# A change to a kernel

A Trainium2 kernel in raw Bass. Each change is traced through the code before it is run; then its result is given, and at the end why.

## The inputs

From the reference program:

~~~python
kernel_name = 'mk_flamingo_gated_d2_seqx_r2_4098f0'
~~~

The reference program's inputs, by name, type and shape:

~~~text
x: float32 [8, 100, 512]
ctx_1024: float32 [8, 722, 512]
mask_Bx1xSxS2_ik0: int32 [8, 1, 100, 722]
g_xattn: float32 [2]
g_ffn: float32 [2]
L0_xattn_w_q: float32 [512, 512]
L0_xattn_b_q: float32 [512]
L0_xattn_w_k: float32 [512, 512]
L0_xattn_b_k: float32 [512]
L0_xattn_w_v: float32 [512, 512]
L0_xattn_b_v: float32 [512]
L0_xattn_w_out: float32 [512, 512]
L0_xattn_b_out: float32 [512]
L0_ffn_gate_w: float32 [512, 64]
L0_ffn_shared_gate_w: float32 [512, 1]
L0_ffn_shared_gate_up_w: float32 [512, 2048]
L0_ffn_shared_down_w: float32 [1024, 512]
L0_ffn_expert_gate_up_w: float32 [64, 512, 512]
L0_ffn_expert_down_w: float32 [64, 256, 512]
L1_xattn_Wq: float32 [512, 512]
L1_xattn_bq: float32 [512]
L1_xattn_Wk: float32 [512, 512]
L1_xattn_bk: float32 [512]
L1_xattn_Wv: float32 [512, 512]
L1_xattn_bv: float32 [512]
L1_xattn_Wo: float32 [512, 512]
L1_xattn_bo: float32 [512]
L1_ffn_gate_w: float32 [512, 8]
L1_ffn_gate_b: float32 [8]
L1_ffn_sh_w1: float32 [512, 2048]
L1_ffn_sh_b1: float32 [2048]
L1_ffn_sh_w2: float32 [2048, 512]
L1_ffn_sh_b2: float32 [512]
L1_ffn_ew1: float32 [8, 512, 2048]
L1_ffn_eb1: float32 [8, 2048]
L1_ffn_ew2: float32 [8, 2048, 512]
L1_ffn_eb2: float32 [8, 512]
~~~

## The kernel

This version passes the check below. Parts that the changes do not touch are left out, as marked.

~~~python
import numpy as np
import concourse.bass as bass
from concourse import mybir
from contextlib import ExitStack
F32 = mybir.dt.float32
F32R = mybir.dt.float32r
I32 = mybir.dt.int32
U32 = mybir.dt.uint32
ALU = mybir.AluOpType
ACT = mybir.ActivationFunctionType
AX = mybir.AxisListType
P = 128
B, S, D = 8, 100, 512
SK = 722
H, DH = 16, 32
DC = D // P
HPC = P // DH
T = B * S
# ... lines 19 to 26 left out
E0, K0, CAP, I0, IS0 = 64, 8, 256, 256, 1024
E1, K1, I1 = 8, 2, 2048
TILES0 = (T * K0 + E0 * P) // P
# ... lines 30 to 36 left out
RING = 6
# ... lines 38 to 41 left out
PARTS = ((0, 0), (0, 1), (1, 0))
# ... lines 43 to 63 left out
def layer_norm(nc, env, loads, inputs=None):
    with ExitStack() as cx:
        def sb(n, s):
            return cx.enter_context(nc.sbuf_tensor(env.name(n), s, F32))
        def sem(n):
            return env.semaphore(n)
# ... lines 70 to 81 left out
        with nc.Block() as block:
# ... lines 83 to 107 left out
            def _(act):
# ... lines 109 to 113 left out
                for t in range(B):
                    act.wait_ge(turned, t + 1)
                    act.activation(xnT[:, :, t * S:(t + 1) * S], pT[t % 2][:, :, :], ACT.Copy).then_inc(copied, 1)
# ... lines 117 to 128 left out
            def _(sp):
                if inputs:
                    x_rows, g_attention, g_ffn = inputs
                    sp.dma_start(env.gate[:, 0:2], g_attention.broadcast_to([P, 2])).then_inc(gate_in, 16)
                    sp.dma_start(env.gate[:, 2:4], g_ffn.broadcast_to([P, 2])).then_inc(gate_in, 16)
# ... lines 134 to 137 left out
def attention(nc, env, layer, masked, w_q, b_q, w_k, b_k, w_v, b_v, w_o, b_o):
    with ExitStack() as cx:
        def sb(n, s, dt=F32):
            return cx.enter_context(nc.sbuf_tensor(env.name(n), s, dt))
        def sem(n):
            return env.semaphore(n)
# ... lines 144 to 150 left out
        NS = len(SPLIT)
        high_ready, low_ready = sem("high_ready"), sem("low_ready")
        with ExitStack() as cq:
# ... lines 154 to 172 left out
            with nc.Block() as block:
                @block.sync
                def _(sp):
                    if ahead:
                        sp.dma_start(bq[:, :], b_q).then_inc(wq_in, 16)
                    sp.dma_start(bo[:, :], b_o.broadcast_to([S, D])).then_inc(bo_in, 16)
# ... lines 179 to 210 left out
                def _(dve):
                    dve.wait_ge(wq_in, 16 if ahead else 32)
                    for n in range(2 * DC):
# ... lines 214 to 221 left out
                        if not ahead and 4 <= n < 4 + NS:
                            k0, k1 = SPLIT[n - 4]
                            dve.wait_ge(high_ready, n - 3)
                            dve.tensor_tensor(ctx[1][:, :, k0:k1], first_raw[:, :, k0:k1],
                                              ctx[0][:, :, k0:k1].bitcast(F32), ALU.subtract).then_inc(low_ready, 1)
                if not ahead:
                    @block.scalar
                    def _(act):
                        for n, (raw_w, w) in enumerate(((wk_raw, wk), (wv_raw, wv))):
                            act.wait_ge(kv_in[n], 16)
                            act.activation(w[0][:, :, :], raw_w[:, :, :], ACT.Copy).then_inc(high_done, 1)
# ... lines 233 to 240 left out
        qb = [[sb(f"qb{p}{part}", [P, DC, S], F32R) for part in ("_high", "_low")] for p in range(2)]
# ... lines 242 to 357 left out
        def split_high(act, part):
            k0, k1 = SPLIT[part]
            act.activation(ctx[0][:, :, k0:k1], raw[:, :, k0:k1], ACT.Copy).then_inc(high_ready, 1)
        def split_low(dve, b, part):
            k0, k1 = SPLIT[part]
            dve.wait_ge(high_ready, b * NS + part + 1)
            dve.tensor_tensor(ctx[1][:, :, k0:k1], raw[:, :, k0:k1], ctx[0][:, :, k0:k1].bitcast(F32), ALU.subtract)\
                .then_inc(low_ready, 1)
# ... lines 366 to 368 left out
        with nc.Block() as block:
            @block.sync
            def _(sp):
                if masked:
                    sp.dma_start(madd[0][:, :].bitcast(I32), env.mask[0]).then_inc(mask_in[0], 16)
                sp.dma_start(raw, env.ctxT[1]).then_inc(ctx_in, 16)
                if masked:
                    sp.dma_start(madd[1][:, :].bitcast(I32), env.mask[1]).then_inc(mask_in[1], 16)
# ... lines 377 to 389 left out
                for t in range(B):
                    sp.wait_ge(xn_done, t + 1)
                    sp.dma_start(env.xn_rows[t * S:(t + 1) * S, :], xn[:, t, :]).then_inc(env.rows_out, 16)
            @block.gpsimd
            def _(pool):
# ... lines 395 to 397 left out
                def prepare(b, p, turn):
# ... lines 399 to 411 left out
                    pool.tensor_tensor(low, src, high.bitcast(F32), ALU.subtract).then_inc(q_ready, 1)
# ... lines 413 to 543 left out
            def _(dve):
# ... lines 545 to 562 left out
                def segments_apart(b, g):
# ... lines 564 to 567 left out
                    dve.tensor_tensor(apart[:, g, :, :], least[:, g, :].unsqueeze(1).broadcast_to([S, 2, HPC]),
                                      less_max[:, g, :, :], ALU.subtract).then_inc(apart_done, 1)
# ... lines 570 to 589 left out
                def layer_norm_of(t0, t1):
                    part = 1 if t0 else 0
# ... lines 592 to 597 left out
                    dve.wait_ge(var_done, t1 + part)
                    dve.tensor_scalar(stats[:, t0:t1, 0], mv[:, t0:t1, 1], EPS, None, ALU.add).then_inc(var_done, 1)
                    dve.wait_ge(std_done, part + 1)
                    dve.reciprocal(rstd[:, t0:t1], std[:, t0:t1]).then_inc(rstd_done, 1)
                    dve.wait_ge(rstd_done, part + 1)
                    for t in range(t0, t1):
                        dve.tensor_scalar(xn[:, t, :], x[:, t, :], mv[:, t, 0:1], rstd[:, t:t + 1],
                                          ALU.subtract, ALU.mult).then_inc(xn_done, 1)
# ... lines 606 to 699 left out
            def _(act):
                def turned(b, g, j):
                    act.wait_ge(pv_mm, b * NG + g + 1)
                    for half in range(2):
                        act.wait_ge(t_mm, 2 * (b * H + g * HPC + j) + half + 1)
                        act.activation(pTs[:, g % 2, j, 3 * half:3 * half + 3, :].rearrange("k c q -> k (c q)"),
                                       pt[:, half, 0:3 * S], ACT.Copy).then_inc(t_out, 1)
# ... lines 707 to 722 left out
                def next_high(b, part):
                    act.wait_ge(ctx_in, b * 16)
                    act.wait_ge(piece_mm, b * NPIECE + (PIECES.index(LAST_READER[part]) + 1 - NPIECE))
# ... lines 726 to 793 left out
                def roots(t0, t1, part):
                    act.wait_ge(var_done, t1 + part + 1)
                    act.activation(std[:, t0:t1], stats[:, t0:t1, 0], ACT.Sqrt).then_inc(std_done, 1)
                roots(0, B - 1, 0)
                for t in range(B):
# ... lines 799 to 801 left out
                    act.activation(xnT[:, :, t * S:(t + 1) * S],
                                   ps[t % HPC][:, 0:DC * S].rearrange("p (c q) -> p c q", c=DC), ACT.Copy).then_inc(xn_copied, 1)
def dense_and_route(nc, env, layer, E, K, gate_b, b_up, w_down, b_down):
    swiglu = layer == 0
# ... lines 806 to 808 left out
    with ExitStack() as cx:
        def sb(n, s, dt=F32):
            return cx.enter_context(nc.sbuf_tensor(env.name(n), s, dt))
        def sem(n):
            return env.semaphore(n)
        def pb(n, s):
            return cx.enter_context(nc.psum_tensor(env.name(n), s, F32))
        xnT, acc, wg, wu = env.xnT, env.acc_tiles, env.wg, env.wu
        UPW = 2 * IS0 if swiglu else I1
        def before_it(*shapes, dt=F32R):
            with ExitStack() as later:
                return [later.enter_context(nc.sbuf_tensor(env.name("after"), s, dt)) for s in shapes]
# ... lines 821 to 839 left out
        ones, before = sb("ones", [P, P]), sb("before", [P, P])
# ... lines 841 to 843 left out
        NS = slots // P
# ... lines 845 to 862 left out
                second, *env.xg_first = [later.enter_context(nc.sbuf_tensor(env.name("after"), s, dt)) for s, dt in (
                    ([P, K, 3, NS], F32R), ([P, D], F32), ([P, D], F32))]
# ... lines 865 to 872 left out
        if not swiglu:
            table = unused[0:NS, :, :]
        slot_at = sb("slot_at", [P, G, K], I32 if swiglu else U32)
        gate_in, up_in, small_in = env.gate_in, env.up_in, sem("small_in")
        NM = 2 if swiglu else 1
# ... lines 878 to 880 left out
        xs, ws = env.xs, [env.ws[0:2], [env.ws[2], sb("ws1_low", [P, DC, NM, P], F32R)]]
        x_high, x_low, w_high, w_low = sem("x_high"), sem("x_low"), sem("w_high"), sem("w_low")
# ... lines 883 to 887 left out
        NT = TILES0 if swiglu else TILES1 + AHEAD1
# ... lines 889 to 899 left out
        texp, tcount = sb("texp", [1, NT]), sb("tcount", [1, 1])
# ... lines 901 to 918 left out
        env.x_in = [sem(f"x_in{p}") for p in range(2 if swiglu else 1)]
        shapes_ready, rows_back, env.sum_begun = sem("shapes_ready"), sem("rows_back"), sem("sum_begun")
# ... lines 921 to 930 left out
        with nc.Block() as block:
            @block.sync
            def _(sp):
                if not swiglu:
                    sp.dma_start(b1[:, :], b_up).then_inc(small_in, 16)
                    sp.dma_start(gb[:, :], gate_b.broadcast_to([P, E])).then_inc(small_in, 16)
                    sp.dma_start(rowb[:, :], b_down.broadcast_to([P, D])).then_inc(small_in, 16)
# ... lines 938 to 944 left out
                if not swiglu:
                    sp.wait_ge(env.rows_out, 16 * B)
# ... lines 947 to 950 left out
                if NDH > 1:
                    sp.wait_ge(w_low, FC)
# ... lines 953 to 970 left out
                if swiglu:
                    sp.wait_ge(up_mm, NP_)
                    for n in range(RING):
                        sp.dma_start(env.ring[:, n, :, :], env.w_expert[n]).then_inc(env.ring_in[n], 16)
                for t in range(G):
                    begin_sum(t)
                sp.wait_ge(env.rows_out, 16 * B)
            @block.gpsimd
            def _(pool):
# ... lines 980 to 1012 left out
                pool.iota(tile_i[:, :], pattern=[[1, NT]], base=0, channel_multiplier=0).then_inc(const_done, 1)
                def split_low(f):
                    pool.wait_ge(w_high, f + 1)
                    pool.sem_inc(passed, 1)
                    pool.tensor_tensor(ws[f % 2][1][:, :, :, :], wu_by_chunk[:, :, :, f * P:(f + 1) * P],
                                       ws[f % 2][0][:, :, :, :].bitcast(F32), ALU.subtract).then_inc(w_low, 1)
                    pool.wait_ge(w_low, f + 1)
                    pool.sem_inc(passed, 1)
# ... lines 1021 to 1054 left out
                if swiglu:
# ... lines 1056 to 1063 left out
                    pool.wait_ge(env.rows_out, 16 * B)
# ... lines 1065 to 1079 left out
                if not swiglu:
                    pool.wait_ge(env.rows_out, 16 * B)
# ... lines 1082 to 1086 left out
            def _(pe):
# ... lines 1088 to 1098 left out
                for n in range(NP_):
# ... lines 1100 to 1117 left out
                    if f < LOWS_BY_POOL:
                        pe.wait_ge(w_low, f + 1)
# ... lines 1120 to 1168 left out
            def _(act):
                act.wait_ge(up_in, 16)
                def split_high(f):
                    if f >= 2:
                        act.wait_ge(up_mm, 2 * f - 2)
                    act.activation(ws[f % 2][0][:, :, :, :], wu_by_chunk[:, :, :, f * P:(f + 1) * P], ACT.Copy)\
                        .then_inc(w_high, 1)
                split_high(0)
                for half in range(2):
                    at = slice(half * TH, (half + 1) * TH)
                    act.activation(xs[0][:, :, at], xnT[:, :, at], ACT.Copy).then_inc(x_high, 1)
                    act.wait_ge(logit_rows, half + 1)
                    act.activation(logitT[:, at], pg[half][0:EX, 0:TH], ACT.Copy).then_inc(logit_rows_out, 1)
# ... lines 1182 to 1186 left out
                def high_of_hidden(n):
                    f, at = n // 2, slice(n % 2 * TH, (n % 2 + 1) * TH)
                    act.wait_ge(up_out, n + 1)
                    act.activation(hidden_high(f)[:, at], hT[:, f, at], ACT.Copy).then_inc(down_high, 1)
# ... lines 1191 to 1196 left out
                for n in range(NP_):
                    f, half = n // 2, n % 2
                    act.wait_ge(up_mm, n + 1)
                    if swiglu:
# ... lines 1201 to 1205 left out
                        act.activation(up[n % 2][:, :], pu[n % 2][:, 0:TH], ACT.Copy).then_inc(up_out, 1)
                    else:
# ... lines 1208 to 1214 left out
                        if n == NP_ - 4:
                            act.wait_ge(w_low, FC)
# ... lines 1217 to 1229 left out
                if swiglu:
                    act.wait_ge(sig_ready, 1)
                    act.wait_ge(env.rows_out, 16 * B)
# ... lines 1233 to 1245 left out
            def _(dve):
                steps = [0]
                def link(ins):
                    steps[0] += 1
                    ins.then_inc(route_step, 1)
                    dve.wait_ge(route_step, steps[0])
                def over_experts(a):
                    return a.unsqueeze(2).broadcast_to([P, G, E])
                for half in range(2):
                    at = slice(half * TH, (half + 1) * TH)
                    dve.wait_ge(x_high, half + 1)
# ... lines 1257 to 1289 left out
                part, n, at = eq[:, :, :, :].rearrange("s t k e -> s t (k e)"), K, 0
                while n > 1:
# ... lines 1292 to 1295 left out
                    part, at = half_sum, at + G * n * E
# ... lines 1297 to 1333 left out
                if swiglu:
# ... lines 1335 to 1341 left out
                    dve.tensor_tensor(weight_low[:, :, :], weight[:, :, :], weight_high[:, :, :].bitcast(F32),
                                      ALU.subtract).then_inc(slots_ready, 1)
# ... lines 1344 to 1347 left out
                if swiglu:
                    for n in range(BY_POOL, NP_):
                        f, half = n // 2, n % 2
                        if half == 0 and f + 1 < FC:
                            late = f + 1
                            dve.wait_ge(w_high, late + 1)
# ... lines 1354 to 1360 left out
                else:
# ... lines 1362 to 1365 left out
                    def low_of_hidden(n, count):
                        f, at = n // 2, slice(n % 2 * TH, (n % 2 + 1) * TH)
                        dve.wait_ge(down_high, count)
                        dve.tensor_tensor(hidden_low[:, f, at], hT[:, f, at], hidden_high(f)[:, at].bitcast(F32), ALU.subtract)\
                            .then_inc(down_low, 1)
                    def low_of_weights(hf, m, count):
                        dve.wait_ge(down_high, count)
                        for f in (2 * m, 2 * m + 1):
                            last = dve.tensor_tensor(down_low_of[hf][:, f, :], wd[hf][:, f, :],
                                                     down_high_of(hf, f).bitcast(F32), ALU.subtract)
# ... lines 1376 to 1381 left out
                def look_up(r):
                    link(dve.tensor_tensor(by_tile[:, :, :],
                                           tile_n[:, r:r + NR].unsqueeze(2).broadcast_to([1, NR, E]),
                                           ends[0:1, :].unsqueeze(1).broadcast_to([1, NR, E]), ALU.is_ge))
                    link(dve.tensor_reduce(texp[:, r:r + NR], by_tile[:, :, :], AX.X, ALU.add))
                def tile_tables():
# ... lines 1388 to 1393 stand in the diff
                        link(dve.tensor_tensor(by_turn, texp[:, :].unsqueeze(2).broadcast_to([1, NT, turns]),
                                               ring_n[:, :].unsqueeze(1).broadcast_to([1, NT, turns]), ALU.is_ge))
                        link(dve.tensor_reduce(turn_of[:, :], by_turn, AX.X, ALU.add))
# ... lines 1397 to 1402 stand in the diff
                    link(dve.tensor_reduce(tcount[:, :], texp[:, 0:NT // step], AX.X, ALU.add))
                    link(dve.tensor_copy(env.tile_count[:, 0:1], tcount[:, :]))
                    link(dve.tensor_scalar(tcount[:, :], tcount[:, :], -1.0, None, ALU.add))
                    link(dve.tensor_copy(env.tile_count[:, 1:2], tcount[:, :]))
                    link(dve.tensor_copy(env.tile_ends[:, 0:E], ends[0:1, :]))
                def slot_ones(t):
                    if t >= 2:
                        dve.wait_ge(slot_mm, t - 1)
                    dve.tensor_tensor(at_row[t % 2][:, :, :], row_n[:, :].unsqueeze(1).broadcast_to([P, K, P]),
                                      slot_row[:, t, :].unsqueeze(2).broadcast_to([P, K, P]), ALU.is_equal)\
                        .then_inc(row_done, 1)
                    dve.tensor_tensor(at_tile[t % 2][:, :, 1, :], column_n[:, :].unsqueeze(1).broadcast_to([P, K, NS]),
                                      slot_tile[:, t, :].unsqueeze(2).broadcast_to([P, K, NS]), ALU.is_equal)\
# ... lines 1416 to 1423 left out
                for n in range(NDH * G):
# ... lines 1425 to 1448 left out
                    if n < NT // NR:
# ... lines 1450 to 1452 left out
                    if n == NT // NR:
# ... lines 1454 to 1463 left out
def experts_swiglu(nc, env, w_expert):
    with ExitStack() as cx:
        def sb(n, s, dt=F32):
            return cx.enter_context(nc.sbuf_tensor(env.name(n), s, dt))
        def sem(n):
            return env.semaphore(n)
        def pb(n, s):
            return cx.enter_context(nc.psum_tensor(env.name(n), s, F32))
        ident = env.ident
        FI = I0 // P
        ring = env.ring
# ... lines 1475 to 1485 stand in the diff
        ring_in, w_ready = env.ring_in, sem("w_ready")
        x_in = env.x_in
        added, sum_at_ready = [sem(f"added{p}") for p in range(2)], sem("sum_at_ready")
        index_ready, passed = sem("index_ready"), sem("passed")
        x_mm, x_ready, gu_mm, silu_done, h_ready = sem("x_mm"), sem("x_ready"), sem("gu_mm"), sem("silu_done"), sem("h_ready")
        h_mm, hT_ready, d_mm, y_ready = sem("h_mm"), sem("hT_ready"), sem("d_mm"), sem("y_ready")
        x_clear = sem("x_clear")
        raw_in, rest_in = [sem(f"raw_in{n}") for n in range(3)], sem("rest_in")
        ctx_high, w_high, ahead_low = sem("ctx_high"), sem("w_high"), sem("ahead_low")
        env.early_banks = [pb(f"pk{n}", [P, 512]) for n in range(EARLY)]
        def last_pair_of(engine):
# ... lines 1497 to 1502 stand in the diff
                def load(e, n):
                    sp.dma_start(ring[:, n, :, :], w_expert[bass.ds(e, 1), :, :, :].rearrange("a p c n -> (a p) c n"))\
                        .then_inc(ring_in[n], 16)
                def arrived(n, turn):
                    sp.wait_ge(ring_in[n], turn * 16 + 16)
                    sp.sem_inc(w_ready, 1)
                def replace(turn, n):
                    ahead = n + 2
                    arrived(ahead % RING, turn - 1 + ahead // RING)
                    e = turn * RING + (n - RING)
                    at = slice(e, e + 1) if isinstance(e, int) else bass.ds(e, 1)
                    ended = sp.value_load(env.tile_ends[0:1, at], min_val=1, max_val=TILES0)
                    sp.wait_ge(d_mm, ended)
                    load(turn * RING + n, n)
                for n in range(2):
                    arrived(n, 0)
                turns, rest = E0 // RING, E0 % RING
                with sp.Fori(1, turns) as turn:
                    for n in range(RING):
                        replace(turn, n)
                for n in range(rest):
                    replace(turns, n)
                for e in range(E0 - RING + 2, E0):
                    arrived(e % RING, e // RING)
# ... lines 1527 to 1532 stand in the diff
            @block.gpsimd
            def _(pool):
                n_pairs = pairs_of(pool)
                for p in range(2):
                    pool.memset(xg[p][:, :], 0.0).then_inc(x_clear, 1)
                pool.wait_ge(x_clear, 2)
                def fetch(t, p):
                    at = slice(t, t + 1) if isinstance(t, int) else bass.ds(t, 1)
# ... lines 1541 to 1543 left out
                    pool.indirect_dma_start(
                        out=xg[p][:, :], out_offset=None, in_=env.xn_rows[:, :],
                        in_offset=bass.IndirectOffsetOnAxis(ap=index_now[p][:, 0:1], axis=0),
                        bounds_check=T - 1, oob_is_err=False).then_inc(x_in[p], 16)
                def fetch_next(i, p):
                    pool.wait_ge(x_mm, i * 2 + (p - 1))
# ... lines 1550 to 1554 left out
                def add_rows(i, p, first=False):
                    t = i * 2 + p
                    at = slice(t, t + 1) if isinstance(t, int) else bass.ds(t, 1)
# ... lines 1558 to 1565 left out
                    pool.indirect_dma_start(
                        out=env.moe_sum[p][:, :], in_=y[p][:, :], in_offset=None, compute_op=ALU.add,
                        out_offset=bass.IndirectOffsetOnAxis(ap=sum_at[p][:, 0:1], axis=0),
# ... lines 1569 to 1588 left out
                    pool.wait_ge(x_in[p], n_pairs * 16 + 16)
                    pool.sem_inc(passed, 1)
            @block.tensor
            def _(pe):
                n_pairs = pairs_of(pe)
                def rows_turned(p, arrived, rows=xg):
                    pe.wait_ge(x_in[p], arrived)
# ... lines 1596 to 1616 stand in the diff
                    for f in range(FI):
# ... lines 1618 to 1624 stand in the diff
                        last = pe.matmul(pd[p][:, :], hT[p][:, f, :], wdn[f], start=f == 0, stop=f == FI - 1)
                    last.then_inc(d_mm, 1)
                def tile(t, i, p, first):
                    gate_up(t, p, lambda: None if first else hidden_turned(t - 1, 1 - p))
                    rows_turned(1 - p, (i + p) * 16 + 16, env.xg_first if first else xg)
                    if not first:
# ... lines 1631 to 1643 left out
            def _(act):
                n_pairs = pairs_of(act)
                act.sem_inc(y_ready, 2)
                def row_out(t, i, p, first=False):
                    act.wait_ge(d_mm, t + 1)
                    if not first:
                        act.wait_ge(added[p], i * 16)
                    at = slice(t, t + 1) if isinstance(t, int) else bass.ds(t, 1)
                    act.activation(y[p][:, :], pd[p][:, :], ACT.Copy, scale=env.slot_weight[:, at]).then_inc(y_ready, 1)
# ... lines 1653 to 1669 stand in the diff
                    act.activation(env.mid_first[0][:, :, k0:k1], env.raw_ahead[2][:, :, k0:k1], ACT.Copy)\
# ... lines 1671 to 1685 stand in the diff
                def hidden_out(t, p):
                    dve.wait_ge(h_mm, t + 1)
                    dve.tensor_copy(hT[p][:, :, :], ph[:, 0:FI, :]).then_inc(hT_ready, 1)
# ... lines 1689 to 1697 stand in the diff
                    tile(i * 2, 0, False)
                    tile(i * 2 + 1, 1, False)
                hidden_out(n_pairs * 2 - 1, 1)
                for n, (k0, k1) in enumerate(SPLIT):
                    dve.wait_ge(ctx_high, n + 1)
                    dve.tensor_tensor(env.mid_first[1][:, :, k0:k1], env.raw_ahead[2][:, :, k0:k1],
                                      env.mid_first[0][:, :, k0:k1].bitcast(F32), ALU.subtract).then_inc(ahead_low, 1)
                for n in range(2):
                    dve.wait_ge(w_high, n + 1)
                    dve.tensor_tensor(env.wide_first[2 * n + 1][:, :, :], env.raw_ahead[n][:, :, :],
                                      env.wide_first[2 * n][:, :, :].bitcast(F32), ALU.subtract).then_inc(ahead_low, 1)
def experts_gelu(nc, env, w_chunks, b_up, b_down):
    with ExitStack() as cx:
        def sb(n, s, dt=F32):
            return cx.enter_context(nc.sbuf_tensor(env.name(n), s, dt))
        def sem(n):
            return env.semaphore(n)
        def pb(n, s):
            return cx.enter_context(nc.psum_tensor(env.name(n), s, F32))
        ident = env.ident
        NQ = I1 // 512
# ... lines 1719 to 1724 left out
        xT = [sb(f"xT{part}", [P, DC, P], F32R) for part in ("_high", "_low")]
        WS, WS_DOWN = (0, 1, 2, 1), {1: 0, 2: 2}
        ws = [[sb(f"ws{n}{part}", [P, 4, 512], F32R) for part in ("_high", "_low")] for n in range(3)]
        x_high = sem("x_high")
        w_high, w_low = [sem(f"w_high{q}") for q in range(NQ)], [sem(f"w_low{q}") for q in range(NQ)]
# ... lines 1730 to 1732 left out
        hs = [sb(f"hs{part}", [P, 2, FQ, P], F32R) for part in ("_high", "_low")]
# ... lines 1734 to 1736 left out
        px = pb("px", [P, DC, P])
# ... lines 1738 to 1744 left out
        x_mm, x_ready, biased, h_ready = sem("x_mm"), sem("x_ready"), sem("biased"), sem("h_ready")
# ... lines 1746 to 1754 left out
        with nc.Block() as block:
# ... lines 1756 to 1778 left out
            def _(pool):
                n_tiles = tiles_of(pool)
                def fetch(t):
# ... lines 1782 to 1785 left out
                    pool.indirect_dma_start(
                        out=xg[:, :], out_offset=None, in_=env.xn_rows[:, :],
                        in_offset=bass.IndirectOffsetOnAxis(ap=index_now[:, 0:1], axis=0)).then_inc(x_in, 16)
# ... lines 1789 to 1802 left out
                def fetch_next(t):
                    pool.wait_ge(x_mm, t)
# ... lines 1805 to 1819 left out
            def _(pe):
                n_tiles = tiles_of(pe)
                pe.sem_inc(down_mm, NQ)
                def rows_turned(t):
# ... lines 1824 to 1826 left out
                    last.then_inc(x_mm, 1)
                rows_turned(0)
                with pe.Fori(0, n_tiles) as t:
                    e = expert_of(pe, t)
                    def up(q):
                        pe.wait_ge(w_low[q], t + 2)
# ... lines 1833 to 1863 left out
                    pe.wait_ge(x_ready, t + 1)
# ... lines 1865 to 1878 left out
            def _(act):
                n_tiles = tiles_of(act)
                def split_high(t, q, e):
                    act.wait_ge(w_in[q], e * 16 + 16)
                    act.activation(ws[WS[q]][0][:, :, :], w[q][:, :, :], ACT.Copy).then_inc(w_high[q], 1)
                def split_down_high(t, q, e):
                    act.wait_ge(w_in[NQ + q], e * 16 + 16)
                    act.activation(ws[WS_DOWN[q]][0][:, :, :], w[NQ + q][:, :, :], ACT.Copy).then_inc(d_high[q], 1)
                def x_high_out(t):
                    act.wait_ge(x_mm, t + 1)
                    act.activation(xT[0][:, :, :], px[:, :, :], ACT.Copy).then_inc(x_high, 1)
# ... lines 1890 to 1893 left out
                with act.Fori(0, n_tiles) as t:
# ... lines 1895 to 1904 left out
                    def hidden_out(q):
                        act.wait_ge(h_mm, t * NQ + q + 1)
                        dst, ready = (hs[0], hs_high) if q in WS_DOWN else (hT, hT_ready)
                        act.activation(dst[:, q // 2], ph[q % 2][:, :, :], ACT.Copy).then_inc(ready, 1)
# ... lines 1909 to 1930 left out
            def _(dve):
# ... lines 1932 to 1934 left out
                for q in range(NQ):
                    dve.sem_inc(w_low[q], 1)
                for q in WS_DOWN:
                    dve.sem_inc(d_low[q], 1)
                def split_low(t, q):
                    dve.wait_ge(w_high[q], t + 1)
                    dve.tensor_tensor(ws[WS[q]][1][:, :, :], w[q][:, :, :], ws[WS[q]][0][:, :, :].bitcast(F32),
                                      ALU.subtract).then_inc(w_low[q], 1)
                def split_down_low(t, q):
                    parts = ws[WS_DOWN[q]]
                    dve.wait_ge(d_high[q], t + 1)
                    dve.tensor_tensor(parts[1][:, :, :], w[NQ + q][:, :, :], parts[0][:, :, :].bitcast(F32),
                                      ALU.subtract).then_inc(d_low[q], 1)
                def x_low_out(t):
                    dve.wait_ge(x_high, t + 1)
                    dve.tensor_tensor(xT[1][:, :, :], px[:, :, :], xT[0][:, :, :].bitcast(F32), ALU.subtract)\
                        .then_inc(x_ready, 1)
# ... lines 1952 to 1991 left out
def combine_and_normalise(nc, env):
    with ExitStack() as cx:
        def sb(n, s, dt=F32):
            return cx.enter_context(nc.sbuf_tensor(env.name(n), s, dt))
        def sem(n):
            return env.semaphore(n)
# ... lines 1998 to 2016 left out
        with nc.Block() as block:
            @block.sync
            def _(sp):
                for t in range(B):
                    for part, sums in zip(moe, env.moe_sum):
                        sp.dma_start(part[:, t, :], sums[t * S:(t + 1) * S, :]).then_inc(sums_in[t], 16)
# ... lines 2023 to 2037 left out
            def _(act):
# ... lines 2039 to 2041 left out
                for i, what in enumerate(MADE_AHEAD):
# ... lines 2043 to 2050 left out
                    else:
                        act.activation(v0[:, what[1], :], bank_of(what)[:, :], ACT.Copy).then_inc(v_out, 1)
                for t in range(B):
                    act.wait_ge(turned, t + 1)
                    act.activation(xnT[:, :, t * S:(t + 1) * S], pT[t % 2][:, :, :], ACT.Copy).then_inc(copied, 1)
            @block.vector
            def _(dve):
                def keys_low(n):
                    g, (k0, k1) = K_AHEAD[n][1], SEG[K_AHEAD[n][2]]
                    dve.wait_ge(k_high, n + 1)
                    dve.scalar_tensor_tensor(out=kT[1][:, g, k0:k1], in0=bank_of(K_AHEAD[n])[:, 0:k1 - k0],
                                             scalar=bk[:, g:g + 1], in1=kT[0][:, g, k0:k1].bitcast(F32),
                                             op0=ALU.add, op1=ALU.subtract).then_inc(k_out, 1)
# ... lines 2064 to 2077 left out
                for t in range(B):
                    dve.tensor_scalar(xn[:, t, :], x[:, t, :], mv[:, t, 0:1], rstd[:, t:t + 1],
                                      ALU.subtract, ALU.mult).then_inc(xn_done, 1)
                keys_low(6)
                keys_low(7)
def program(nc, a, out):
    env = Env()
# ... lines 2085 to 2088 left out
    env.name = name
    held = []
    def semaphore(n):
        held.append(nc.alloc_semaphore(name(n)))
        return held[-1]
    env.semaphore = semaphore
# ... lines 2095 to 2098 left out
    env.ctxT, env.mask = a["ctxT"], a["mask"]
    env.xn_rows = nc.dram_tensor("xn_rows", [TOKEN_ROWS, D], F32).ap()
    env.moe_sums = [nc.dram_tensor(f"moe_sum{n}", [MOE_ROWS, D], F32).ap() for n in range(2)]
    env.x_rows = nc.dram_tensor("x_rows", [T, D], F32).ap()
    slot_table = nc.dram_tensor("slot_table", [SLOTS1 + G * P * K1, 2], F32).ap()
    with ExitStack() as cx:
        def sb(n, s, dt=F32):
            return cx.enter_context(nc.sbuf_tensor(n, s, dt))
        with nc.sbuf_tensor("hidden_high", [P, 8, T], F32R) as hidden_high, nc.sbuf_tensor("last_high", [P, 1, D], F32R) as last_high:
            env.hidden_high, env.last_high = hidden_high, last_high
        with nc.sbuf_tensor("x_tiles", [P, G, D], F32) as x_tiles:
            env.x_tiles = x_tiles
        env.x = sb("x", [S, B, D])
        with nc.sbuf_tensor("after_xnT", [P, K0, 3, SLOTS0 // P], F32R) as after_xnT:
            env.after_xnT = [after_xnT]
        env.xnT, env.ident = sb("xnT", [P, DC, T]), sb("ident", [P, P])
        env.gate = sb("gate", [P, 4])
        env.inputs = (a["x"], a["g_xattn"], a["g_ffn"])
        def first(side, *shapes):
            with ExitStack() as cx:
                return [cx.enter_context(nc.sbuf_tensor(name("first"), s, dt, side=side)) for s, dt in shapes]
        env.mid_first = first("left", *[([P, DC, SK], F32R)] * 2)
        weights = [([P, DC, D], F32R)] * 4
        attends = first("right", *weights, ([P, DC, D], F32), ([P, DC, T], F32), ([P, KC, D], F32),
                        ([P, DC, S], F32), *[([S, SK], F32)] * 2)
        env.wide_first, env.wide_later = attends[0:4], attends[4:]
        kept = first("left", ([P, 2 * DC * SK], F32), *[([P, DC], F32)] * 3, ([P, KC, D], F32),
                     ([P, 2, HPC, KC, S], F32), *[([P, DC, SK], F32R)] * 2, *[([P, DC, D], F32)] * 2, ([P, DC, SK], F32))
        env.kT, env.raw_ahead = kept[6:8], kept[8:11]
        env.wq_ahead, env.bk_ahead = first("left", ([P, 2 * DC * SK + 5232], F32), ([P, DC, D], F32), ([P, DC], F32))[1:]
        env.kv_ahead = [a[f"l1_{n}"] for n in ("wk", "wv", "bk", "wq")]
        def attend(layer):
            pre = f"l{layer}_"
            attention(nc, env, layer, layer == 0, *(a[pre + n] for n in ("wq", "bq", "wk", "bk", "wv", "bv", "wo", "bo")))
# ... lines 2133 to 2141 stand in the diff
            env.slot_token, env.slot_weight = table("slot_token", [P, SLOTS0 // P], U32), table("slot_weight", [P, SLOTS0 // P])
        def layer_of(layer, dense_args, experts):
            EX = E0 + 1 if layer == 0 else E1
            NM = 2 if layer == 0 else 1
            env.wu, *rest = first("right", ([P, DC, 2048], F32), *[([P, DC, T], F32R)] * 2, *[([P, DC, NM, P], F32R)] * 3,
                                 ([P, G, EX - 1 if layer == 0 else EX], F32R))
            env.xs, env.ws, env.chosen_r = rest[0:2], rest[2:5], rest[5]
# ... lines 2149 to 2151 left out
            with nc.sbuf_tensor(f"mid{layer}", [P, 2 * DC * SK], F32) as mid, ExitStack() as held_here:
                env.mid = mid
                env.xn, env.acc_tiles = (mid[rows, 0:n * D].rearrange("s (t n) -> s t n", n=D)
                                         for rows, n in ((slice(0, S), B), (slice(0, P), G)))
# ... lines 2156 to 2165 left out
                env.gate_in, env.up_in, env.rows_out = semaphore("gate_in"), semaphore("up_in"), semaphore("rows_out")
                pre = f"l{layer}_"
                env.gate_w, env.w_up = a[pre + "gate"], a[pre + "up"]
                with ExitStack() as until_experts:
                    right = held_here if layer == 0 else until_experts
                    env.ring = right.enter_context(nc.sbuf_tensor(f"ring{layer}", [P, RING, DC + I0 // P, D], F32, side="right"))
                    if layer == 0:
                        env.ring_in = [semaphore(f"ring_in{n}") for n in range(RING)]
# ... lines 2174 to 2180 left out
        env.moe_sum, env.w_expert = env.moe_sums[0:2], a["l0_ew"]
        layer_of(0, (E0, K0, None, None, a["l0_down"], None), lambda: experts_swiglu(nc, env, a["l0_ew"]))
        env.slot_table, env.moe_sum = slot_table, [out.rearrange("b s n -> (b s) n")]
        layer_of(1, (E1, K1, a["l1_gate_b"], a["l1_up_b"], a["l1_down"], a["l1_down_b"]),
                 lambda: experts_gelu(nc, env, a["l1_ew"], a["l1_eb1"], a["l1_eb2"]))
def lay_out(i):
# ... lines 2187 to 2193 left out
    def row(b):
# ... lines 2195 to 2228 left out
~~~

## The check

Each version is built for the chip and then run in the instruction-level simulator with its race detector on. The run must end, and the outputs must be finite and agree with the reference within bounds. A version can fail by a data race, a semaphore race, a deadlock, NaN or inf, wrong values, a read of memory that it has not written, or a refusal by the build. The simulator fills memory that was never written with NaN and refuses most reads of bytes that still belong to an earlier tile.

## Change 1, to the kernel above

~~~diff
--- before.py
+++ after.py
@@ -1388,6 +1388,8 @@
                     link(dve.tensor_scalar(texp[:, :], texp[:, :], float(E - 1), None, ALU.min))
                     link(dve.tensor_copy(env.tile_expert[:, 0:NT], texp[:, :]))
                     if swiglu:
+                        link(dve.tensor_copy(env.tile_expert[:, NT:NT + 2], texp[:, NT - 1:NT].broadcast_to([1, 2])))
+                    if swiglu:
                         turns = E // RING
                         by_turn = by_tile[:, :, :].rearrange("a r e -> a (r e)")[:, 0:NT * turns]                            .rearrange("a (t n) -> a t n", n=turns)
                         link(dve.tensor_copy(ring_n[:, :], ring_i[:, :]))
@@ -1397,6 +1399,7 @@
                         link(dve.scalar_tensor_tensor(out=texp[:, :], in0=turn_of[:, :], scalar=-float(RING),
                                                       in1=texp[:, :], op0=ALU.mult, op1=ALU.add))
                         link(dve.tensor_copy(env.tile_buffer[:, 0:NT], texp[:, :]))
+                        link(dve.tensor_copy(env.tile_buffer[:, NT:NT + 2], texp[:, NT - 1:NT].broadcast_to([1, 2])))
                     step = 2 if swiglu else 1
                     evens = tile_n[:, :].rearrange("a (n s) -> a n s", s=step)[:, :, 0]
                     link(dve.tensor_scalar(texp[:, 0:NT // step], evens, ends[0:1, E - 1:E], None, ALU.is_lt))
@@ -1475,11 +1478,13 @@
         index_now = [sb(f"index_now{p}", [P, 1], U32) for p in range(2)]
         sum_at = [sb(f"sum_at{p}", [P, 1], U32) for p in range(2)]
         xg = [sb(f"xg{p}", [P, D]) for p in range(2)]
-        xT = [sb(f"xT{p}", [P, DC, P]) for p in range(2)]
+        xT = [sb(f"xT{part}", [P, DC, P], F32R) for part in ("_high", "_low")]
         sg = [sb(f"sg{p}", [P, I0]) for p in range(2)]
         h = [sb(f"h{p}", [P, I0]) for p in range(2)]
         hT = [sb(f"hT{p}", [P, FI, P]) for p in range(2)]
         y = [sb(f"y{p}", [P, D]) for p in range(2)]
+        ws = [[sb(f"ws{p}{part}", [P, DC, 2 * I0], F32R) for part in ("_high", "_low")] for p in range(2)]
+        x_high, w_high, w_low, parts_done = sem("x_high"), sem("w_high"), sem("w_low"), sem("parts_done")
         px, ph = pb("px", [P, DC, P]), pb("ph", [P, 4, P])
         pgu = [pb(f"pgu{p}", [P, 2 * I0]) for p in range(2)]
         pd = [pb(f"pd{p}", [P, D]) for p in range(2)]
@@ -1497,6 +1502,10 @@
             return engine.value_load(env.tile_count[0:1, 1:2], min_val=MIN_PAIRS0 - 1, max_val=TILES0 // 2 - 1)
         def pairs_of(engine):
             return engine.value_load(env.tile_count[0:1, 0:1], min_val=MIN_PAIRS0, max_val=TILES0 // 2)
+        def gate_up_weights(engine, t):
+            at = slice(t, t + 1) if isinstance(t, int) else bass.ds(t, 1)
+            place = engine.value_load(env.tile_buffer[0:1, at], min_val=0, max_val=RING - 1)
+            return ring[:, bass.ds(place, 1), 0:DC, :].rearrange("p a c n -> p (a c) n")
         with nc.Block() as block:
             @block.sync
             def _(sp):
@@ -1527,6 +1536,7 @@
                 for n, (there, src) in enumerate(((env.raw_ahead[2], env.ctxT[0]), (env.raw_ahead[0], env.kv_ahead[0]),
                                                   (env.raw_ahead[1], env.kv_ahead[1]))):
                     sp.dma_start(there[:, :, :], src).then_inc(raw_in[n], 16)
+                sp.wait_ge(parts_done, 1)
                 sp.dma_start(env.bk_ahead[:, :], env.kv_ahead[2]).then_inc(rest_in, 16)
                 sp.dma_start(env.wq_ahead[:, :, :], env.kv_ahead[3]).then_inc(rest_in, 16)
                 sp.wait_ge(rest_in, 32)
@@ -1596,21 +1606,20 @@
                     for c in range(DC):
                         last = pe.transpose(px[:, c, :], rows[p][:, c * P:(c + 1) * P], ident[:, :])
                     last.then_inc(x_mm, 1)
-                def weights(t, row):
+                def down_weights(t):
                     at = slice(t, t + 1) if isinstance(t, int) else bass.ds(t, 1)
                     place = pe.value_load(env.tile_buffer[0:1, at], min_val=0, max_val=RING - 1)
-                    return [ring[:, bass.ds(place, 1), row + n, :].rearrange("p a n -> p (a n)")
-                            for n in range(DC if row == 0 else FI)]
+                    return [ring[:, bass.ds(place, 1), DC + n, :].rearrange("p a n -> p (a n)") for n in range(FI)]
                 def gate_up(t, p, between):
-                    at = slice(t, t + 1) if isinstance(t, int) else bass.ds(t, 1)
-                    e = pe.value_load(env.tile_expert[0:1, at], min_val=0, max_val=E0 - 1)
-                    wgu = weights(t, 0)
-                    pe.wait_ge(w_ready, e + 1)
+                    pe.wait_ge(w_low, t + 1)
                     pe.wait_ge(x_ready, t + 1)
                     for c in range(DC):
                         if c == DC // 2:
                             between()
-                        last = pe.matmul(pgu[p][:, :], xT[p][:, c, :], wgu[c], start=c == 0, stop=c == DC - 1)
+                        for i, j in PARTS:
+                            last = pe.matmul(pgu[p][:, :], xT[i][:, c, :], ws[p][j][:, c, :],
+                                             start=c == 0 and (i, j) == PARTS[0],
+                                             stop=c == DC - 1 and (i, j) == PARTS[-1])
                     last.then_inc(gu_mm, 1)
                 def hidden_turned(t, p):
                     pe.wait_ge(h_ready, t + 1)
@@ -1618,7 +1627,7 @@
                         last = pe.transpose(ph[:, f, :], h[p][:, f * P:(f + 1) * P], ident[:, :])
                     last.then_inc(h_mm, 1)
                 def down(t, p):
-                    wdn = weights(t, DC)
+                    wdn = down_weights(t)
                     pe.wait_ge(y_ready, t + 1)
                     pe.wait_ge(hT_ready, t + 1)
                     for f in range(FI):
@@ -1653,17 +1662,33 @@
                 def silu(t, p):
                     act.wait_ge(gu_mm, t + 1)
                     act.activation(sg[p][:, :], pgu[p][:, 0:I0], ACT.Silu).then_inc(silu_done, 1)
-                silu(0, 0)
-                silu(1, 1)
+                def x_high_out(t):
+                    act.wait_ge(x_mm, t + 1)
+                    act.activation(xT[0][:, :, :], px[:, :, :], ACT.Copy).then_inc(x_high, 1)
+                def split_high(t, p):
+                    at = slice(t, t + 1) if isinstance(t, int) else bass.ds(t, 1)
+                    e = act.value_load(env.tile_expert[0:1, at], min_val=0, max_val=E0 - 1)
+                    wgu = gate_up_weights(act, t)
+                    act.wait_ge(w_ready, e + 1)
+                    act.activation(ws[p][0][:, :, :], wgu, ACT.Copy).then_inc(w_high, 1)
+                def units(t, p):
+                    silu(t, p)
+                    x_high_out(t + 1)
+                    split_high(t + 2, p)
+                x_high_out(0)
+                split_high(0, 0)
+                split_high(1, 1)
+                units(0, 0)
+                units(1, 1)
                 row_out(0, 0, 0, True)
-                silu(2, 0)
+                units(2, 0)
                 row_out(1, 0, 1, True)
-                silu(3, 1)
+                units(3, 1)
                 row_out(2, 1, 0)
                 with act.Fori(2, n_pairs) as i:
-                    silu(i * 2, 0)
+                    units(i * 2, 0)
                     row_out(i * 2 - 1, i - 1, 1)
-                    silu(i * 2 + 1, 1)
+                    units(i * 2 + 1, 1)
                     row_out(i * 2, i, 0)
                 act.wait_ge(raw_in[0], 16)
                 for k0, k1 in SPLIT:
@@ -1671,15 +1696,23 @@
                         .then_inc(ctx_high, 1)
                 last_pair = last_pair_of(act)
                 row_out(last_pair * 2 + 1, last_pair, 1)
+                act.wait_ge(w_low, last_pair * 2 + 3)
+                act.sem_inc(parts_done, 1)
                 for n in range(2):
                     act.wait_ge(raw_in[n + 1], 16)
                     act.activation(env.wide_first[2 * n][:, :, :], env.raw_ahead[n][:, :, :], ACT.Copy).then_inc(w_high, 1)
             @block.vector
             def _(dve):
                 n_pairs = pairs_of(dve)
-                def rows_out(t, p):
-                    dve.wait_ge(x_mm, t + 1)
-                    dve.tensor_copy(xT[p][:, :, :], px[:, :, :]).then_inc(x_ready, 1)
+                def rows_out(t):
+                    dve.wait_ge(x_high, t + 1)
+                    dve.tensor_tensor(xT[1][:, :, :], px[:, :, :], xT[0][:, :, :].bitcast(F32), ALU.subtract)\
+                        .then_inc(x_ready, 1)
+                def split_low(t, p):
+                    wgu = gate_up_weights(dve, t)
+                    dve.wait_ge(w_high, t + 1)
+                    dve.tensor_tensor(ws[p][1][:, :, :], wgu, ws[p][0][:, :, :].bitcast(F32), ALU.subtract)\
+                        .then_inc(w_low, 1)
                 def hidden(t, p):
                     dve.wait_ge(silu_done, t + 1)
                     dve.tensor_tensor(h[p][:, :], sg[p][:, :], pgu[p][:, I0:], ALU.mult).then_inc(h_ready, 1)
@@ -1689,9 +1722,11 @@
                 def tile(t, p, first):
                     if not first:
                         hidden_out(t - 1, 1 - p)
-                    rows_out(t + 1, 1 - p)
+                    split_low(t + 1, 1 - p)
+                    rows_out(t + 1)
                     hidden(t, p)
-                rows_out(0, 0)
+                rows_out(0)
+                split_low(0, 0)
                 tile(0, 0, True)
                 tile(1, 1, False)
                 with dve.Fori(1, n_pairs) as i:
@@ -2133,9 +2168,9 @@
         def routing_tables(layer, held_here):
             def table(n, s, dt=F32):
                 return held_here.enter_context(nc.sbuf_tensor(f"{n}{layer}", s, dt))
-            env.tile_expert, env.tile_count = table("tile_expert", [1, TILES0], I32), table("tile_count", [1, 2], I32)
+            env.tile_expert, env.tile_count = table("tile_expert", [1, TILES0 + 2], I32), table("tile_count", [1, 2], I32)
             env.tile_ends = table("tile_ends", [1, E0], I32)
-            env.tile_buffer = table("tile_buffer", [1, TILES0], I32)
+            env.tile_buffer = table("tile_buffer", [1, TILES0 + 2], I32)
             env.index_first = [table(f"index_first{p}_", [P, 1], U32) for p in range(2 if layer == 0 else 1)]
             if layer == 1:
                 env.xg_first = [table("xg_first", [P, D])]
~~~

### Trace

1. The hunks, in order.
- Routing: `tile_expert[:, NT:NT + 2]` and `tile_buffer[:, NT:NT + 2]` receive the last tile's values, for layer 0.
- Allocation: `xT` becomes an F32R high/low pair. `ws` adds four [P, 4, 512] F32R buffers, and `x_high, w_high, w_low, parts_done` are made.
- `gate_up_weights` reads a ring slot through a register.
- SP: `sp.wait_ge(parts_done, 1)` comes before the `bk_ahead` and `wq_ahead` loads.
- PE: `gate_up` waits on `w_low` and runs three products per chunk into `pgu[p]`. `weights` becomes `down_weights`.
- ACT: `x_high_out`, `split_high` and `units` are added; the tail waits on `w_low` and raises `parts_done`.
- DVE: `rows_out` now subtracts, and `split_low` is added.
- Tables grow to TILES0 + 2.

2. Tables. TILES0 = (800·8 + 64·128)/128 = 114. The pair count is at most 57, so the last prefetch is `split_high(t + 2)` with t = 113, index 115. The table has 116 entries. The expert copy is taken before `texp` is reused for turns, the buffer copy after `texp` holds the slot, and both are chained by `link`. Slots 114 and 115 are written before use.

3. Space. Each `ws` buffer is 4·512·4 = 8192 B, so 32768 B are added; `xT` keeps its size and the tables gain 16 B. Does this reach `raw_ahead`? Measured from the end of the region of `mid` (23104 B), `wq_ahead` starts at 5232·4 = 20928 B. `raw_ahead[0]` starts at 96 + 12288 + 19200 + 23104 = 54688 B (KC taken as 6). If the old tiles ended by 20928 B, the new end is at most 20928 + 32768 + 16 = 53712 B, below 54688 B. The lines that size the tables are partly left out, so that bound is conditional. `wq_ahead` does fall within the new `ws` area, which is why `parts_done` exists.

4. `parts_done`. With n pairs, DVE performs `split_low` for tiles 0 to 2n, giving 2n + 1 increments. ACT waits for `last_pair * 2 + 3` = 2n + 1. For n = 57 both are 115. The last row output before it waits for `d_mm` 2n, so PE has finished with `ws`. The unawaited `split_high(2n + 1)` writes `ws[1][0]`; from the 20928 B start `wq_ahead` covers 8192 B, which by allocation order lies in the `ws[0]` pair. That write is not met under the bound of step 3.

5. Start-up and steady state. `x_high_out(0)` needs `x_mm` 1; `split_high(0, 0)` and `(1, 1)` need `w_ready`. DVE runs `rows_out(0)` and `split_low(0, 0)`, so `x_ready` = 1 and `w_low` = 1, and `gate_up(0)` runs. At a middle tile, `units(4, 0)` passes `silu` at `gu_mm` 5, then rewrites `xT[0]` with tile 5, whose last reader was the matmul for tile 4, and fills `ws[0][0]` with tile 6. `gu_mm` 5 implies `w_low` 5, so DVE has read `ws[0][0]`. `split_low(5, 1)` rewrites `ws[1][1]` after `w_high` 6, which ACT raised only after `gu_mm` 4, the matmul that last read it. `px` is rewritten by `rows_turned` after `gate_up` has waited for `x_ready`, which follows both readers. These close.

6. Can the two-tile prefetch deadlock with SP? Expert E's `w_ready` increment stands in the `replace` that loads E + 4, behind the `replace` that waits for the end of E − 3. At `units(t)`, `split_high(t + 2)` may therefore need `d_mm` for tile t − 1, or for tile t if experts are empty. `x_high_out(t + 1)` is already past, so DVE can finish `rows_out(t + 1)` and `split_low(t + 1)`; PE can run `gate_up(t + 1)` and `down(t)`. `y_ready` needs t + 1, and the two preset units plus row outputs 0 to t − 2 give exactly that. SP advances; no cycle.

7. Operands. All new reads start at partition 0, so the Trainium skill's VectorE page warning about inputs in different quadrants does not apply. `pgu[p]` is [P, 512] fp32, one 2 KiB bank, and only the first product of the group has `start`. ACT and DVE may read PSUM.

8. The new names. The added line binds `w_high`. A few lines below, an unchanged line stands: `ctx_high, w_high, ahead_low = sem("ctx_high"), sem("w_high"), sem("ahead_low")`. It rebinds the Python name before any of the closures runs. So `split_high`, `split_low` and the tail all use this second semaphore, and the first is idle. Does the count still agree for the tile loop? Yes: the second semaphore starts at zero, and `split_high(t)` raises it to t + 1, all from ACT.

9. Does the tail still work? ACT ends with, for n in 0, 1: `act.activation(env.wide_first[2 * n][:, :, :], env.raw_ahead[n][:, :, :], ACT.Copy).then_inc(w_high, 1)`. These raise `w_high` from 2n_pairs + 2 to 2n_pairs + 4. DVE still waits `dve.wait_ge(w_high, n + 1)`, that is 1 and 2. Those values were reached by `split_high(0, 0)` and `split_high(1, 1)`, at the start of the phase. The waits hold nothing back.

10. Is another wait enough to order the pair? DVE's preceding waits are `ctx_high` 1 to 3, raised by ACT before `row_out` of the last tile, before its wait on `w_low`, and before its waits on `raw_in[1]` and `raw_in[2]`. After the three context subtractions DVE goes straight to `tensor_tensor(env.wide_first[2 * n + 1], env.raw_ahead[n], env.wide_first[2 * n])`. Nothing orders its read of `wide_first[0]` after ACT's write. Its read of `raw_ahead[0]` is also unordered with the SP load, since only ACT waits for `raw_in[1]`. The overview page of the Trainium skill supports the point: engines run independently and meet only through semaphores.

11. Other effects. DVE may also write `wide_first[1]`, in the right-hand region shared with `ring` if the allocations coincide, while `down` of the last tile still reads the ring. The exact addresses are partly unseen. The address of `xg_first` against `ws` depends on left-out lines as well.

12. Weighing. The fault in steps 8 to 10 is on every schedule: the waits are met from the first tiles, leaving a DVE read and an ACT write of the same `wide_first` bytes unordered, and a DVE read against a DMA write of `raw_ahead`. All increments of `w_high` come from ACT in one order, so the semaphore itself is not ambiguous, and no instruction blocks. Wrong or stale values in layer 1's key and value weights would follow, but the race detector should meet the memory conflict first. The forecast is a data race in the tail of `experts_swiglu`.

Verdict before the run: it fails with a data race (chance of passing: 4 in 100).

### Result

The version failed with a data race.

~~~text
RaceCondition: Single-core race (core 0)
READ(first_21) without proper synchronization with prior op WRITE(first_21) that updates raw_in1_325 to 16, but this READ only waited on raw_in1_325 >= 0. The prior op is SDMA packets on HWDGE queue of SP (qSPDynamicHW) engines 0,1,2,3,4,5,6,7,8,9,10,11,12,13,14,15 (#126 on engine 0).
Prior Instruction I-9682 :  SP DMACopy out=[dt.float32@first_21_set:[[2048, 128], [1, 2048]]] in=[dt.float32@in_l1_wk_set:[[2048, 128], [1, 2048]]] queue=qSPDynamicHW mode=Copy oob_is_err=True cce_op=AluOpType.bypass single_packet=False ant_dge_precooked=True  update:S[raw_in1_325]+=16
Current Instruction I-10691 : DVE TensorTensor wait:S[w_high_329]>=1 out=[dt.float32r@first_4_set:[[2048, 128], [1, 2048]]] in=[dt.float32@first_21_set:[[2048, 128], [1, 2048]], dt.float32@first_3_set:[[2048, 128], [1, 2048]]] op=AluOpType.subtract  update:S[ahead_low_330]++1
~~~

## Trying a fix

Steps 8 to 10 found this fault: first_21 is raw_ahead[0], first_3 and first_4 are wide_first[0] and [1], and w_high_329>=1 is met by split_high(0, 0), long before ACT's wait on raw_in1_325. The tail needs its own semaphore, counted from zero.

~~~diff
--- before.py
+++ after.py
@@ -1497,5 +1497,5 @@
         x_clear = sem("x_clear")
         raw_in, rest_in = [sem(f"raw_in{n}") for n in range(3)], sem("rest_in")
-        ctx_high, w_high, ahead_low = sem("ctx_high"), sem("w_high"), sem("ahead_low")
+        ctx_high, wide_high, ahead_low = sem("ctx_high"), sem("wide_high"), sem("ahead_low")
         env.early_banks = [pb(f"pk{n}", [P, 512]) for n in range(EARLY)]
         def last_pair_of(engine):
@@ -1701,5 +1701,5 @@
                 for n in range(2):
                     act.wait_ge(raw_in[n + 1], 16)
-                    act.activation(env.wide_first[2 * n][:, :, :], env.raw_ahead[n][:, :, :], ACT.Copy).then_inc(w_high, 1)
+                    act.activation(env.wide_first[2 * n][:, :, :], env.raw_ahead[n][:, :, :], ACT.Copy).then_inc(wide_high, 1)
             @block.vector
             def _(dve):
@@ -1739,5 +1739,5 @@
                                       env.mid_first[0][:, :, k0:k1].bitcast(F32), ALU.subtract).then_inc(ahead_low, 1)
                 for n in range(2):
-                    dve.wait_ge(w_high, n + 1)
+                    dve.wait_ge(wide_high, n + 1)
                     dve.tensor_tensor(env.wide_first[2 * n + 1][:, :, :], env.raw_ahead[n][:, :, :],
                                       env.wide_first[2 * n][:, :, :].bitcast(F32), ALU.subtract).then_inc(ahead_low, 1)
~~~

DVE's waits for wide_high 1 and 2 now follow ACT's two copies, and through them the loads counted by raw_in[1] and raw_in[2]. They also follow the last d_mm. The tile loop keeps w_high from zero, and the number of semaphores is unchanged. What remains is a second fault behind the first: an overlap of ws with wq_ahead or raw_ahead, whose addresses rest on left-out lines. The bounds of steps 3 and 4 make that unlikely. Chance of passing: 83 in 100.

The patched version passed the check.

The run confirms that DVE's tail waits, now on `wide_high`, order its reads; the patched version was not run on a chip. The patch cures the fault: it restores the order that ACT's copies gave and adds none beyond it. It gives up no part of the change, and the printed lines show no other rebound name to mend. The three hunks were tested only together. A semaphore of its own is one cure, not the only one: waiting on the shared `w_high` for the tile loop's full count plus n + 1 would order the reads too (not run). The forecast's address risk leaned on left-out lines.

## Why change 1 failed

The deciding rule comes from the Trainium skill's DMA page: only the full semaphore count means that a load has landed. DVE had no path from that count to its read, so a chip may read stale key weights as well (not run).

Before the change only ACT's two copies raised the tail's semaphore, each behind `act.wait_ge(raw_in[n + 1], 16)`, so DVE's waits for 1 and 2 carried the loads' order too.

The trace in hindsight. Steps 8 to 10 decided it.

Step 6 is false in "or for tile t if experts are empty". A left-out line raises every expert's `tiles` to at least 1, so an empty expert takes a tile too, E − 3 ends with tile t − 1 at the latest, and there is no cycle. The patched version keeps the need for `d_mm` of tile t − 1 at most, and its run did not hang. The earlier `gate_up(t)` too waited on `w_ready` before `between()` turned the hidden rows of tile t − 1, which `down` of that tile needs, and with at least one tile for each expert it closed no cycle either.

"`ctx_high` 1 to 3" rests on `SPLIT`, left out; step 3 is conditional on left-out lines. Step 11's `wide_first[1]` write ahead of the last `down` has the same cause and is gone in the patched version, where DVE's wait on `wide_high` follows the last `row_out`.

To carry over. When a change adds a semaphore variable to a long function, search that function for a later assignment of the same name, then recount every wait on the surviving semaphore with all its increments.
